# A change to a kernel

A Trainium2 kernel in Tile for eight cores. Each change is traced through the code before it is run; then its result is given, and at the end why.

## The inputs

From the reference program:

~~~python
kernel_name = 'mk_vit_tower_d1_tok_img1024_r4_361add'
~~~

The reference program's inputs, by name, type and shape, before any split over the cores:

~~~text
x: bfloat16 [16, 1, 1024, 256]
L0_tok_W1: bfloat16 [256, 128]
L0_tok_b1: bfloat16 [128]
L0_tok_W2: bfloat16 [128, 1]
L0_tok_b2: bfloat16 [1]
L0_attn_W_k: bfloat16 [256, 256]
L0_attn_W_v: bfloat16 [256, 256]
L0_attn_W_q: bfloat16 [256, 256]
L0_ffn_W1: bfloat16 [8, 1024, 256]
L0_ffn_b1: bfloat16 [8, 1024]
L0_ffn_W2: bfloat16 [8, 256, 1024]
L0_ffn_b2: bfloat16 [8, 256]
~~~

## The kernel

This version passes the check below.

~~~python
import concourse.bass as bass
import concourse.tile as tile
from concourse import mybir
from concourse.libnrt import PhysicalAddress, get_dma_mask_from_physical, logical_to_physical_core_id
from concourse.masks import make_identity
F32 = mybir.dt.float32
BF = mybir.dt.bfloat16
AF = mybir.ActivationFunctionType
OP = mybir.AluOpType
ET = mybir.EngineType
T = 16
D = 256
NH = 16
HW = 1024
def input_shard_spec():
    c = ("core_a", "core_b", "hbm")
    return {
        "x": (None, None, c, None),
        "L0_ffn_W1": (c, None, None),
        "L0_ffn_b1": (c, None),
        "L0_ffn_W2": (c, None, None),
        "L0_ffn_b2": (c, None),
    }
def kernel(tc, ins, outs):
    nc = tc.nc
    x = ins["x"]
    out = outs[0]
    PE, ACT, DVE, POOL = nc.tensor, nc.scalar, nc.vector, nc.gpsimd
    BATCHES = [(0, 2), (2, 4)] + [(u, u + 1) for u in range(4, T)]
    GROUPS = [(0, 2), (2, 4), (4, 6)] + [(u, u + 1) for u in range(6, T)]
    from contextlib import ExitStack
    with ExitStack() as es:
        es.enter_context(nc.allow_low_precision(reason="bf16 state and activations"))
        cp = es.enter_context(tc.sbuf_pool(name="const", bufs=1))
        sp = es.enter_context(tc.sbuf_pool(name="state", bufs=2))
        wp = es.enter_context(tc.sbuf_pool(name="work", bufs=2))
        xs = cp.tile([128, T, D], BF, name="xs")
        xv = x[:, 0, :, :].rearrange("t b d -> b t d")
        wn = cp.tile([128, 3, 2, D], BF, name="wn")
        w1 = cp.tile([128, 8, D], BF, name="w1")
        w2 = cp.tile([128, 2, 1024], BF, name="w2")
        b1 = cp.tile([128, 8], BF, name="b1")
        b2 = cp.tile([1, D], BF, name="b2")
        def ldx(eng, i):
            eng.dma_start(out=xs[:, 4 * i:4 * i + 4, :], in_=xv[:, 4 * i:4 * i + 4, :])
        def ldw(eng, i):
            nm = ("L0_attn_W_k", "L0_attn_W_q", "L0_attn_W_v")[i]
            eng.dma_start(out=wn[:, i], in_=ins[nm][:, :].rearrange("(c p) d -> p c d", p=128))
        ident = cp.tile([128, 128], BF, name="ident")
        nident = cp.tile([128, 128], BF, name="nident")
        eps = cp.tile([128, 1], F32, name="eps")
        sel = cp.tile([128, 128], BF, name="sel")
        mhalf = cp.tile([128, 4], F32, name="mhalf")
        scr = cp.tile([128, 1], F32, name="scr")
        wT = cp.tile([128, 2, 3 * D], BF, name="wT")
        xT = cp.tile([128, 2, T * 128], BF, name="xT")
        cdiag = cp.tile([128, 128], BF, name="cdiag")
        coff = cp.tile([128, 128], BF, name="coff")
        dg = cp.tile([128, T, 128], BF, name="dg")
        sd = cp.tile([128, T], F32, name="sd")
        wr = cp.tile([128, 2, 3 * D], BF, name="wr")
        qs = cp.tile([128, T, D], BF, name="qs")
        kn = cp.tile([128, T, D], BF, name="kn")
        mr = cp.tile([128, 2 * D], BF, name="mr")
        mg = cp.tile([128, 2 * D], BF, name="mg")
        cg = cp.tile([128, D], BF, name="cg")
        mall = cp.tile([128, 8, 2 * D], BF, name="mall")
        call = cp.tile([128, 8, D], BF, name="call")
        ybuf = cp.tile([128, T, D], BF, name="ybuf")
        recv = cp.tile([128, 7, T, D], BF, name="recv")
        hbuf = cp.tile([128, T, D], BF, name="hbuf")
        st = cp.tile([128, T, 6], F32, name="st")
        mv = cp.tile([128, T, 2], F32, name="mv")
        rs = cp.tile([128, T], F32, name="rs")
        ks = cp.tile([128, T, 32], F32, name="ks")
        st2 = cp.tile([128, T, 6], F32, name="st2")
        mv2 = cp.tile([128, T, 2], F32, name="mv2")
        ve2 = cp.tile([128, T], F32, name="ve2")
        rs2 = cp.tile([128, T], F32, name="rs2")
        w2T = cp.tile([128, 8, D], BF, name="w2T")
        kb = cp.tile([128, T, D], BF, name="kb")
        kr = cp.tile([128, T, 32], BF, name="kr")
        clo = cp.tile([1, D], BF, name="clo")
        groups = [list(range(8))]
        es.enter_context(tc.manual_schedule(engines={ET.PE, ET.Activation, ET.DVE, ET.Pool}))
        for i in range(2):
            nc.sync.dma_start(out=xs[:, 2 * i:2 * i + 2, :], in_=xv[:, 2 * i:2 * i + 2, :])
        ldw(nc.scalar, 0)
        ldx(nc.scalar, 1)
        ldw(nc.sync, 2)
        ldw(nc.sync, 1)
        ldx(nc.sync, 2)
        ldx(nc.sync, 3)
        nc.sync.dma_start(out=w2[:], in_=ins["L0_ffn_W2"][0].rearrange("(c p) o -> p c o", p=128))
        nc.sync.dma_start(out=w1[:], in_=ins["L0_ffn_W1"][0].rearrange("(c p) d -> p c d", p=128))
        nc.sync.dma_start(out=b1[:], in_=ins["L0_ffn_b1"][0].rearrange("(c p) -> p c", p=128))
        nc.sync.dma_start(out=b2[:], in_=ins["L0_ffn_b2"][:, :])
        DVE.memset(eps[:], 1e-5)
        ACT.activation(scr[:], eps[:], AF.Sqrt)
        make_identity(nc, ident[:])
        DVE.tensor_scalar(nident[:], ident[:], -1.0, None, OP.mult)
        POOL.memset(coff[:], -1.0 / D)
        DVE.tensor_tensor(cdiag[:], ident[:], coff[:], OP.add)
        POOL.memset(sel[:], 0.0)
        POOL.memset(sel[0:2, :], 1.0)
        POOL.memset(mhalf[:], -0.5)
        POOL.memset(cg[:], 0.0)
        def rstt(b):
            DVE.scalar_tensor_tensor(ks[:, 4 * b:4 * b + 4, :], sd[:, 4 * b:4 * b + 4].unsqueeze(2).broadcast_to([128, 4, 32]), 1e-6, ks[:, 4 * b:4 * b + 4, :], OP.mult, OP.add)
        def rrec(b, t0=0, t1=4):
            DVE.reciprocal(kr[:, 4 * b + t0:4 * b + t1, :].rearrange("p t n -> p (t n)"), ks[:, 4 * b + t0:4 * b + t1, :].rearrange("p t n -> p (t n)"))
        def recipk(b):
            rstt(b)
            rrec(b)
        def knmul(b):
            DVE.tensor_tensor(
                kn[:, 4 * b:4 * b + 4, :].rearrange("p t (c j n) -> p (t c) j n", c=2, j=8),
                kb[:, 4 * b:4 * b + 4, :].rearrange("p t (c j n) -> p (t c) j n", c=2, j=8),
                kr[:, 4 * b:4 * b + 4, :].rearrange("p t (c n) -> p (t c) n", c=2).unsqueeze(2).broadcast_to([128, 8, 8, NH]),
                OP.mult)
        def diag(t, eng):
            if eng is POOL:
                POOL.tensor_tensor(dg[:, t, :], nident[:], sd[:, t:t + 1].broadcast_to([128, 128]), OP.mult)
            elif eng is ACT:
                ACT.activation(dg[:, t, :], nident[:], AF.Copy, scale=sd[:, t:t + 1])
            else:
                DVE.tensor_scalar(dg[:, t, :], nident[:], sd[:, t:t + 1], None, OP.mult)
        p1 = es.enter_context(tc.psum_pool(name="p1", bufs=1))
        def bank(name):
            return p1.tile([128, 512], F32, name=name)
        rot = {"a": 0, "b": 0}
        ROT = {"a": ("A0", "A1", "z"), "b": ("sqp", "qp", "pt", "dps0")}
        def rbank(r):
            rot[r] += 1
            return bank(ROT[r][(rot[r] - 1) % len(ROT[r])])
        def bfv(t):
            return t[:].bitcast(BF)
        if True:
            POOLSQ = (0, 1, 3, 5)
            ACTSQ = (2, 7)
            pks = {}
            sqs = {}
            wps = {}
            def wtr(m):
                wps[m] = bfv(rbank("a"))[:, 0:512].rearrange("p (a c b) -> p a c b", a=2, c=2)
                for kc in range(2):
                    for c in range(2):
                        PE.transpose(wps[m][:, kc, c, :], wn[:, m, c, kc * 128:(kc + 1) * 128], ident[:])
            def wcp(m, kc, eng):
                o_ = wr[:, kc, m * D:(m + 1) * D].rearrange("p (c j n) -> p c j n", c=2, j=8)
                i_ = wps[m][:, kc].rearrange("p c (n j) -> p c j n", j=8)
                (ACT.copy if eng is ACT else DVE.tensor_copy)(o_, i_)
            def wcen(m):
                p = rbank("b")[:].rearrange("p (a c) -> p a c", a=2)
                for kc in range(2):
                    for k2 in range(2):
                        PE.matmul(p[:, kc, :], (cdiag if k2 == kc else coff)[:], wr[:, k2, m * D:(m + 1) * D], start=k2 == 0, stop=k2 == 1)
                wps[m] = p
            def wfin(m):
                ACT.copy(wT[:, :, m * D:(m + 1) * D], wps[m])
            def m_trans0(nm, u):
                p = bfv(bank(nm)).rearrange("p (u c h i) -> p u c h i", u=2, c=2, h=2)
                for v in range(2):
                    for c in range(2):
                        for hc in range(2):
                            PE.transpose(p[:, v, c, hc, :], w2[:, hc, (2 * (u + v) + c) * 128:(2 * (u + v) + c + 1) * 128], ident[:])
                wps[10 + u] = p
            def m_tcopy(u, eng=None):
                v = u % 2
                (DVE.tensor_copy if eng is DVE else ACT.copy)(w2T[:, 2 * u:2 * u + 2, :].rearrange("p c (h o) -> p c h o", h=2), wps[10 + u - v][:, v])
            def stats(u):
                for t in (2 * u, 2 * u + 1):
                    DVE.bn_stats(st[:, t, :], xs[:, t, :])
            def aggr(u):
                for t in (2 * u, 2 * u + 1):
                    DVE.bn_aggr(mv[:, t, :], st[:, t, :])
            def stdv(b):
                ACT.activation(sd[:, 4 * b:4 * b + 4], mv[:, 4 * b:4 * b + 4, 1], AF.Sqrt, bias=eps[:, 0:1])
            pts0 = {}
            def xtr(u):
                pts0[u] = bfv(rbank("a"))[:, 0:512].rearrange("p (a c b) -> p a c b", a=2, c=2)
                for i in range(2):
                    for kc in range(2):
                        PE.transpose(pts0[u][:, i, kc, :], xs[:, 2 * u + i, kc * 128:(kc + 1) * 128], ident[:])
            def xcp(u, eng):
                o_ = xT[:, :, 2 * u * 128:(2 * u + 2) * 128].rearrange("p k (i b) -> p i k b", i=2)
                (ACT.copy if eng is ACT else DVE.tensor_copy)(o_, pts0[u])
            def kproj(u):
                pk = rbank("b")[:].rearrange("p (a c) -> p a c", a=2)
                for i in range(2):
                    t = 2 * u + i
                    for kc in range(2):
                        PE.matmul(pk[:, i, :], xT[:, kc, t * 128:(t + 1) * 128], wT[:, kc, 0:D], start=kc == 0, stop=kc == 1)
                pks[u] = pk
            def kcopy(u):
                ACT.copy(kb[:, 2 * u:2 * u + 2, :], pks[u])
                sqs[u] = hbuf[:, 2 * u:2 * u + 2, :]
                kv = kb[:, 2 * u:2 * u + 2, :]
                if u in ACTSQ:
                    ACT.activation(sqs[u], pks[u], AF.Square)
                else:
                    if u in POOLSQ:
                        POOL.tensor_tensor(sqs[u], kv, kv, OP.mult)
            def dsq(u):
                kv = kb[:, 2 * u:2 * u + 2, :]
                DVE.tensor_tensor(sqs[u], kv, kv, OP.mult)
            kps = {}
            def kred(b):
                kp = rbank("a")[:, 0:128]
                for i in range(2):
                    sv = sqs[2 * b + i].rearrange("p t (c j n) -> p j t c n", c=2, j=8)
                    for j in range(8):
                        PE.matmul(kp[:, i * 64:(i + 1) * 64].rearrange("p (t c n) -> p t c n", t=2, c=2), ident[:], sv[:, j], start=j == 0 and i == 0, stop=j == 7, skip_group_check=True)
                kps[b] = kp
            def ksqrt(b):
                ACT.activation(ks[:, 4 * b:4 * b + 4, :].rearrange("p t n -> p (t n)"), kps[b], AF.Sqrt)
            warm = bank("dps1")
            def fill2(n):
                w = bank("A0")
                for i in range(n):
                    PE.matmul(w[:, 0:128], ident[:], nident[:], start=True, stop=True, skip_group_check=True)
            def fill(n):
                for i in range(n):
                    PE.matmul(warm[:, 0:128], ident[:], nident[:], start=True, stop=True, skip_group_check=True)
            fill(14)
            xtr(0)
            stats(0)
            xcp(0, DVE)
            wtr(0)
            wcp(0, 0, ACT)
            wcp(0, 1, DVE)
            xtr(1)
            fill(2)
            xcp(1, DVE)
            wcen(0)
            wfin(0)
            aggr(0)
            xtr(2)
            xcp(2, DVE)
            wtr(2)
            wcp(2, 0, ACT)
            wcp(2, 1, ACT)
            kproj(0)
            kcopy(0)
            stats(1)
            for u in range(1, 8):
                if u == 4:
                    aggr(2)
                    aggr(3)
                if u == 5:
                    aggr(4)
                    aggr(5)
                if u + 2 < 8:
                    xtr(u + 2)
                    xcp(u + 2, DVE)
                if u == 2:
                    wtr(1)
                    aggr(1)
                if u == 3:
                    wcen(2)
                    wcp(1, 0, ACT)
                    wcp(1, 1, ACT)
                    stdv(0)
                kproj(u)
                kcopy(u)
                if u == 3:
                    wfin(2)
                    kred(0)
                if u == 4:
                    ksqrt(0)
                    wcen(1)
                    stats(5)
                if u == 5:
                    wfin(1)
                    recipk(0)
                if u <= 3:
                    stats(u + 1)
                if u == 4:
                    for t in (1, 2, 3):
                        diag(t, POOL)
                if u == 6:
                    DVE.reciprocal(rs[:, 0:4], sd[:, 0:4])
                    dsq(4)
                    kred(1)
                    dsq(6)
            knmul(0)
            stdv(1)
            stdv(2)
            ksqrt(1)
            kred(2)
            ksqrt(2)
            kred(3)
            ksqrt(3)
            for t in range(4, 8):
                diag(t, POOL)
        S = [None, None]
        Q = {}
        dps = {}
        def bj(ap):
            return ap.rearrange("p (j n) -> p j n", j=8).unsqueeze(2).broadcast_to([128, 8, 8, NH])
        def v4(ap):
            return ap.rearrange("p (j i n) -> p j i n", j=8, i=8)
        def vproj(t):
            for h in range(2):
                d = bank(f"dps{h}")[:, 0:128]
                for kc in range(2):
                    PE.matmul(d, xT[:, kc, t * 128:(t + 1) * 128], wT[:, kc, 2 * D + h * 128:2 * D + (h + 1) * 128], start=kc == 0, stop=(kc == 1 and t == 0), skip_group_check=True)
                dps[t, h] = d
        qp = {}
        def qproj(u):
            p = bank("qp")[:].rearrange("p (a c) -> p a c", a=2)
            for i in range(2):
                t = 2 * u + i
                for kc in range(2):
                    PE.matmul(p[:, i, :], xT[:, kc, t * 128:(t + 1) * 128], wT[:, kc, D:2 * D], start=kc == 0, stop=kc == 1)
            qp[u] = p
        def qcopy(u):
            for i in range(2):
                t = 2 * u + i
                if u == 0:
                    DVE.tensor_scalar(qs[:, t, :], qp[u][:, i, :], rs[:, t:t + 1], None, OP.mult)
                else:
                    ACT.activation(qs[:, t, :], qp[u][:, i, :], AF.Copy, scale=rs[:, t:t + 1])
        sqp = {}
        sls = {}
        def qred(t, h):
            if h == 0:
                sqp[t] = bank("qp" if t == T - 1 else "sqp")[:, 0:D]
            for j in range(8):
                PE.matmul(sqp[t][:, h * 128:(h + 1) * 128], ident[:], Q[t, h][:, j * 128:(j + 1) * 128], start=(h == 0 and j == 0), stop=j == 7, skip_group_check=True)
        def sqv(t):
            return sqp[t].rearrange("p (c i n) -> p c i n", c=2, i=8)
        def silu_a(t):
            sl = wp.tile([128, D], BF, name="sl")
            ACT.activation(sl[:].rearrange("p (c n i) -> p c i n", c=2, i=8), sqv(t), AF.Silu)
            sls[t] = [sl]
        def silu_b(t):
            sc = wp.tile([128, D], BF, name="sc")
            ACT.copy(sc[:].rearrange("p (c n i) -> p c i n", c=2, i=8), sqv(t))
            sls[t].append(sc)
        def silu(t):
            silu_a(t)
            silu_b(t)
        os_ = {}
        def post_o(t):
            os_[t] = wp.tile([128, D], BF, name="o")
            DVE.tensor_tensor(os_[t][:], sls[t][0][:], sls[t][1][:], OP.mult)
        def post_h(t):
            DVE.tensor_tensor(hbuf[:, t, :], os_[t][:], xs[:, t, :], OP.add)
        def post_s(t):
            DVE.bn_stats(st2[:, t, :], hbuf[:, t, :])
        def post_a(t):
            DVE.bn_aggr(mv2[:, t, :], st2[:, t, :])
        def group_of(t):
            for (a, b) in GROUPS:
                if a <= t < b:
                    return a, b
        def post_v(t):
            a, b = group_of(t)
            if t == b - 1:
                DVE.tensor_scalar(ve2[:, a:b], mv2[:, a:b, 1], 1e-5, None, OP.add)
                power(a, b)
        def power(a, b):
            POOL.tensor_tensor(rs2[:, a:b], ve2[:, a:b], mhalf[:, 0:b - a], OP.pow)
        def power4(b):
            POOL.tensor_tensor(rs[:, 4 * b:4 * b + 4], sd[:, 4 * b:4 * b + 4], mhalf[:], OP.pow)
        hns = {}
        pts = {}
        hTs = {}
        zs = {}
        def hnorm(t, eng):
            hn = wp.tile([128, 128], BF, name="hn", bufs=4)
            if eng is DVE:
                DVE.tensor_scalar(hn[:], ident[:], rs2[:, t:t + 1], None, OP.mult)
            else:
                ACT.activation(hn[:], ident[:], AF.Copy, scale=rs2[:, t:t + 1])
            hns[t] = hn
        def htrans(us, nm="pt"):
            pt = bank(nm)[:].rearrange("p (a k b) -> p a k b", a=2, k=2)
            for i, u in enumerate(us):
                for kc in range(2):
                    PE.matmul(pt[:, i, kc, :], hbuf[:, u, kc * 128:(kc + 1) * 128], hns[u][:], start=(i == 0 and kc == 0), stop=True, skip_group_check=True)
            pts[us[0]] = pt
        def hcopy(us, eng=None):
            n = len(us)
            hT = wp.tile([128, 2, 2, 128], BF, name="hT")
            (DVE.tensor_copy if eng is DVE else ACT.copy)(hT[:, 0:n], pts[us[0]][:, 0:n])
            for i, u in enumerate(us):
                hTs[u] = hT[:, i]
        def zmm(us, nm="z"):
            zb = bank(nm)
            for i, u in enumerate(us):
                g = u // 2
                z = zb[:, i * D:(i + 1) * D]
                PE.matmul(z, ident[:], hbuf[:, u, :], start=True, stop=False)
                PE.matmul(z, sel[:], call[:, g, :], start=False, stop=False)
                for kc in range(2):
                    PE.matmul(z, hTs[u][:, kc, :], mall[:, g, kc * D:(kc + 1) * D], start=False, stop=kc == 1)
            zs[us[0]] = zb
        def ycopy(us, eng=None):
            n = len(us)
            (DVE.tensor_copy if eng is DVE else ACT.copy)(ybuf[:, us[0]:us[0] + n, :].rearrange("p t d -> p (t d)"), zs[us[0]][:, 0:n * D])
        P = {}
        U = {}
        dd = {}
        A = {}
        def mulP(t, h):
            P[h] = wp.tile([128, HW], BF, name=f"P{h}", bufs=1)
            for c in range(2):
                r = slice(c * 512, (c + 1) * 512)
                k = kn[:, t, h * 128 + c * 64:h * 128 + (c + 1) * 64].rearrange("p (j n) -> p j n", j=4).unsqueeze(2).broadcast_to([128, 4, 8, NH])
                DVE.tensor_tensor(P[h][:, r].rearrange("p (j i n) -> p j i n", j=4, i=8), S[h][:, r].rearrange("p (j i n) -> p j i n", j=4, i=8), k, OP.mult)
        def red(t, h):
            for j in range(8):
                PE.matmul(dps[t, h], dg[:, t, :], P[h][:, j * 128:(j + 1) * 128], start=False, stop=j == 7, skip_group_check=True)
        def delta(t, h):
            dd[h] = wp.tile([128, 128], BF, name=f"d{h}")
            if t == 0:
                DVE.tensor_scalar(dd[h][:], dps[t, h], rs[:, t:t + 1], None, OP.mult)
            else:
                ACT.activation(dd[h][:], dps[t, h], AF.Copy, scale=rs[:, t:t + 1])
        def mulU(t, h):
            U[h] = wp.tile([128, HW], BF, name=f"U{h}")
            DVE.tensor_tensor(
                v4(U[h][:]), dd[h][:].rearrange("p (i n) -> p i n", i=8).unsqueeze(1).broadcast_to([128, 8, 8, NH]),
                bj(kn[:, t, h * 128:(h + 1) * 128]), OP.mult)
        def addS():
            for c in range(2):
                A[0, c] = bank(f"A{c}")
                PE.matmul(A[0, c][:], ident[:], S[0][:, c * 512:(c + 1) * 512], start=True, stop=False)
        def addU():
            for c in range(2):
                PE.matmul(A[0, c][:], ident[:], U[0][:, c * 512:(c + 1) * 512], start=False, stop=True)
        def addV():
            A[1] = wp.tile([128, HW], BF, name="A1")
            DVE.tensor_tensor(A[1][:], S[1][:], U[1][:], OP.add)
        def tanh(t, h):
            Sn = sp.tile([128, HW], BF, name=f"S{h}", bufs=3)
            if t == 0:
                ACT.activation(Sn[:], U[h][:], AF.Tanh)
            elif h == 0:
                for c in range(2):
                    ACT.activation(Sn[:, c * 512:(c + 1) * 512], A[0, c][:], AF.Tanh)
            else:
                for c in range(2):
                    ACT.activation(Sn[:, c * 512:(c + 1) * 512], A[1][:, c * 512:(c + 1) * 512], AF.Tanh)
            S[h] = Ss[t, h] = Sn
        Ss = {}
        def mulQ(t, h, eng):
            Q[t, h] = wp.tile([128, HW], BF, name=f"Q{h}", bufs=3)
            eng.tensor_tensor(v4(Q[t, h][:]), v4(Ss[t, h][:]), bj(qs[:, t, h * 128:(h + 1) * 128]), OP.mult)
        mp = {}
        def m_mm(hc, c0, c1):
            if hc not in mp:
                mp.setdefault("m", bank("z") if "m" not in mp else mp["m"])
                mp[hc] = mp["m"][:, hc * D:(hc + 1) * D]
            for c in range(c0, c1):
                PE.matmul(mp[hc], w1[:, c, hc * 128:(hc + 1) * 128], w2T[:, c, :], start=(c == 0 and hc == 0), stop=c == 7, skip_group_check=True)
        def m_copy():
            ACT.copy(mr[:], mp["m"][:])
        def m_cen():
            mp["c"] = bank("z")
            for kc in range(2):
                for k2 in range(2):
                    PE.matmul(mp["c"][:, kc * D:(kc + 1) * D], (cdiag if k2 == kc else coff)[:], mr[:, k2 * D:(k2 + 1) * D], start=k2 == 0, stop=k2 == 1)
        def m_fin():
            ACT.copy(mg[:], mp["c"][:])
        def m_bias():
            mp["b"] = bank("pt")[0:1, 0:D]
            for c in range(8):
                PE.matmul(mp["b"], b1[:, c:c + 1], w2T[:, c, :], start=c == 0, stop=False)
            PE.matmul(mp["b"], ident[0:1, 0:1], b2[:], start=False, stop=True)
        def m_bhi():
            ACT.copy(cg[0:1, :], mp["b"])
        def m_blo():
            DVE.tensor_tensor(clo[:], mp["b"], cg[0:1, :], OP.subtract)
            nc.sync.dma_start(out=cg[1:2, :], in_=clo[:])
        with tc.collective(replica_groups=groups, shared_outs=[mall[:], call[:], recv[:]], sems=2 + len(BATCHES)) as cc:
            def m_send(i):
                dst, src = ((mall, mg), (call, cg))[i]
                cc.remote_dma_broadcast_einops(dst[:], src[:], remote_sem=cc.sems[i], repeat="R p f -> S p R f")
                cc.wait_inc(cc.sems[i], 16, acquire=[dst[:]])
            def send(bi):
                t0, t1 = BATCHES[bi]
                sem = cc.sems[2 + bi]
                for arm in tc.SwitchCoreId([ET.Pool, ET.SP], n=256):
                    rank = arm.logical % 8
                    node = arm.node_id_4
                    base = arm.logical - rank
                    phys = [logical_to_physical_core_id(base + r, node) for r in range(8)]
                    if rank != 0:
                        dst = PhysicalAddress.from_phys(phys[0])
                        cc.remote_dma(
                            recv[:, rank - 1, t0:t1, :], ybuf[:, t0:t1, :], remote_sem=sem,
                            pid=dst.pnc, routing_id=dst.rid,
                            dma_engine_mask=get_dma_mask_from_physical(phys[rank], phys[0]))
                    else:
                        ov = out[t0:t1].rearrange("t b d -> b t d")
                        nc.sync.dma_start(out=ov[0:128], in_=ybuf[:, t0:t1, :])
                        inc = sum(bin(get_dma_mask_from_physical(phys[r], phys[0])).count("1") for r in range(1, 8))
                        cc.wait_inc(sem, inc, acquire=[recv[:, :, t0:t1, :]])
                        for t in range(t0, t1):
                            nc.sync.dma_start(out=out[t, 128:].rearrange("(r p) d -> p r d", p=128), in_=recv[:, :, t, :])
            done = [0]
            QDVE = (0, 9, 13)
            def do_y(us, eng=None):
                ycopy(us, eng)
                for u in us:
                    if u == BATCHES[done[0]][1] - 1:
                        send(done[0])
                        done[0] += 1
            def hstep(u):
                return u + 5 if u <= 4 else u + 4
            def m_all(f, *a):
                return lambda: f(*a)
            EARLY_ACT = {
                1: [m_all(m_tcopy, 3)],
                2: [m_all(m_copy)],
                3: [m_all(m_fin)],
                4: [m_all(m_bhi)],
            }
            EARLY_PE = {
                0: [m_all(m_mm, 0, 0, 4), m_all(m_mm, 1, 0, 4)],
                1: [m_all(m_mm, 0, 4, 8), m_all(m_mm, 1, 4, 8)],
                2: [m_all(m_cen)],
                3: [m_all(m_bias)],
            }
            def stat1(t):
                DVE.bn_stats(st[:, t, :], xs[:, t, :])
            def stat_end():
                for u in (6, 7):
                    aggr(u)
                DVE.tensor_scalar(sd[:, 12:16], mv[:, 12:16, 1], 1e-5, None, OP.add)
            def sd3():
                DVE.tensor_tensor(sd[:, 12:16], sd[:, 12:16], rs[:, 12:16], OP.mult)
            EXTRA = {
                1: [m_all(recipk, 1)],
                2: [m_all(knmul, 1)],
                3: [m_all(rstt, 2), m_all(rrec, 2, 0, 2)],
                4: [m_all(rrec, 2, 2, 4)],
                5: [m_all(stat1, 12), m_all(stat1, 13)],
                6: [m_all(knmul, 2)],
                7: [m_all(stat1, 14), m_all(stat1, 15), m_all(stat_end)],
                8: [m_all(sd3)],
                9: [m_all(rstt, 3), m_all(rrec, 3, 0, 2)],
                10: [m_all(rrec, 3, 2, 4)],
                11: [m_all(knmul, 3)],
            }
            ADIAG = {3: 8, 4: 9, 5: 10, 6: 11, 9: 12, 10: 13, 11: 14, 12: 15}
            vproj(0)
            qproj(0)
            m_trans0("pt", 2)
            m_trans0("z", 0)
            for t in range(T):
                last = t == T - 1
                hns_t, hcs_t, zs_t = [[u for u in range(T) if hstep(u) == t - d] for d in (0, 1, 2)]
                if t > 0:
                    mulP(t, 0)
                    red(t, 0)
                if hcs_t:
                    htrans(hcs_t)
                if t > 0:
                    mulP(t, 1)
                    red(t, 1)
                if zs_t:
                    zmm(zs_t)
                if last:
                    mulQ(14, 1, POOL)
                if t >= 2:
                    silu_a(t - 2)
                if t == 0:
                    ACT.activation(scr[:], eps[:], AF.Silu)
                delta(t, 0)
                if t >= 2:
                    silu_b(t - 2)
                if hcs_t:
                    hcopy(hcs_t)
                delta(t, 1)
                for f in EXTRA.get(t, ()):
                    f()
                if t >= 3:
                    post_s(t - 3)
                mulU(t, 0)
                if t >= 3:
                    post_a(t - 3)
                if t >= 2:
                    post_o(t - 2)
                mulU(t, 1)
                if t >= 2:
                    post_h(t - 2)
                if t >= 3:
                    post_v(t - 3)
                if t > 0:
                    addU()
                    addV()
                if t - 1 in QDVE:
                    mulQ(t - 1, 1, DVE)
                if last:
                    post_s(13)
                if t == 0:
                    m_tcopy(0, DVE)
                    m_tcopy(1, DVE)
                    qcopy(0)
                    DVE.reciprocal(rs[:, 4:12], sd[:, 4:12])
                for f in EARLY_ACT.get(t, ()):
                    f()
                if t == 4:
                    m_blo()
                tanh(t, 0)
                if zs_t:
                    do_y(zs_t)
                for u in hns_t:
                    hnorm(u, ACT)
                if t in ADIAG:
                    diag(ADIAG[t], ACT)
                if t % 2 == 1 and not last:
                    qcopy((t + 1) // 2)
                tanh(t, 1)
                if t == 0:
                    m_tcopy(2)
                if t in (3, 5):
                    m_send({3: 0, 5: 1}[t])
                if not last:
                    mulQ(t, 0, POOL)
                    if t not in QDVE and t != 14:
                        mulQ(t, 1, POOL)
                if t == 7:
                    power4(3)
                if last:
                    zmm(hcs_t)
                if t + 1 < T:
                    vproj(t + 1)
                if t % 2 == 0 and t < 14:
                    qproj((t + 2) // 2)
                if 1 <= t and not last:
                    qred(t - 1, 0)
                    qred(t - 1, 1)
                for f in EARLY_PE.get(t, ()):
                    f()
                if not last:
                    addS()
            qred(14, 0)
            htrans([11])
            post_a(13)
            post_v(13)
            do_y([10])
            mulQ(15, 0, DVE)
            hcopy([11])
            qred(14, 1)
            zmm([11], "A0")
            silu(14)
            mulQ(15, 1, DVE)
            hnorm(12, DVE)
            qred(15, 0)
            htrans([12], "A1")
            hcopy([12])
            do_y([11])
            qred(15, 1)
            hnorm(13, DVE)
            post_o(14)
            post_h(14)
            zmm([12], "pt")
            silu(15)
            htrans([13], "dps0")
            post_s(14)
            post_o(15)
            post_a(14)
            hcopy([13])
            post_h(15)
            post_v(14)
            zmm([13], "z")
            do_y([12])
            post_s(15)
            do_y([13])
            post_a(15)
            hnorm(14, DVE)
            post_v(15)
            htrans([14], "dps1")
            hcopy([14])
            zmm([14], "sqp")
            do_y([14])
            hnorm(15, DVE)
            htrans([15], "A0")
            hcopy([15])
            zmm([15], "A1")
            do_y([15])
~~~

## The check

Each version is built for the chip and then run in the instruction-level simulator with its race detector on. The run must end, and the outputs must be finite and agree with the reference within bounds. A version can fail by a data race, a semaphore race, a deadlock, NaN or inf, wrong values, a read of memory that it has not written, or a refusal by the build. The simulator fills memory that was never written with NaN and refuses most reads of bytes that still belong to an earlier tile. Tile gives a tile its slot at its first write; tiles of one tag take their slots in the order in which the code first writes them, while other ready work may be reordered; a deadlock over slots is found when the kernel is built.

## Change 1, to the kernel above

~~~diff
--- before.py
+++ after.py
@@ -446,9 +446,12 @@
                     ACT.activation(Sn[:, c * 512:(c + 1) * 512], A[1][:, c * 512:(c + 1) * 512], AF.Tanh)
             S[h] = Ss[t, h] = Sn
         Ss = {}
-        def mulQ(t, h, eng):
-            Q[t, h] = wp.tile([128, HW], BF, name=f"Q{h}", bufs=3)
-            eng.tensor_tensor(v4(Q[t, h][:]), v4(Ss[t, h][:]), bj(qs[:, t, h * 128:(h + 1) * 128]), OP.mult)
+        def mulQ(t, h, eng, j0=0, j1=8):
+            if (t, h) not in Q:
+                Q[t, h] = wp.tile([128, HW], BF, name=f"Q{h}", bufs=3)
+            k = qs[:, t, h * 128 + j0 * 16:h * 128 + j1 * 16].rearrange("p (j n) -> p j n", n=NH).unsqueeze(2).broadcast_to([128, j1 - j0, 8, NH])
+            r = slice(j0 * 128, j1 * 128)
+            eng.tensor_tensor(Q[t, h][:, r].rearrange("p (j i n) -> p j i n", i=8, n=NH), Ss[t, h][:, r].rearrange("p (j i n) -> p j i n", i=8, n=NH), k, OP.mult)
         mp = {}
         def m_mm(hc, c0, c1):
             if hc not in mp:
@@ -502,7 +505,8 @@
                         for t in range(t0, t1):
                             nc.sync.dma_start(out=out[t, 128:].rearrange("(r p) d -> p r d", p=128), in_=recv[:, :, t, :])
             done = [0]
-            QDVE = (0, 9, 13)
+            QDVE = (0,)
+            QSPL = range(6, 14)
             def do_y(us, eng=None):
                 ycopy(us, eng)
                 for u in us:
@@ -541,8 +545,7 @@
                 5: [m_all(stat1, 12), m_all(stat1, 13)],
                 6: [m_all(knmul, 2)],
                 7: [m_all(stat1, 14), m_all(stat1, 15), m_all(stat_end)],
-                8: [m_all(sd3)],
-                9: [m_all(rstt, 3), m_all(rrec, 3, 0, 2)],
+                9: [m_all(sd3), m_all(rstt, 3), m_all(rrec, 3, 0, 2)],
                 10: [m_all(rrec, 3, 2, 4)],
                 11: [m_all(knmul, 3)],
             }
@@ -557,39 +560,46 @@
                 if t > 0:
                     mulP(t, 0)
                     red(t, 0)
+                if t >= 3:
+                    post_s(t - 3)
                 if hcs_t:
                     htrans(hcs_t)
+                if zs_t:
+                    zmm(zs_t)
+                if t % 2 == 1 and 3 <= t <= 13:
+                    qproj((t + 1) // 2)
                 if t > 0:
                     mulP(t, 1)
                     red(t, 1)
-                if zs_t:
-                    zmm(zs_t)
+                    addS()
                 if last:
                     mulQ(14, 1, POOL)
-                if t >= 2:
-                    silu_a(t - 2)
                 if t == 0:
                     ACT.activation(scr[:], eps[:], AF.Silu)
                 delta(t, 0)
                 if t >= 2:
-                    silu_b(t - 2)
+                    silu(t - 2)
                 if hcs_t:
                     hcopy(hcs_t)
                 delta(t, 1)
+                if zs_t:
+                    do_y(zs_t)
+                for u in hns_t:
+                    hnorm(u, ACT)
+                if t - 1 in QSPL:
+                    mulQ(t - 1, 1, DVE, 6, 8)
                 for f in EXTRA.get(t, ()):
                     f()
-                if t >= 3:
-                    post_s(t - 3)
                 mulU(t, 0)
                 if t >= 3:
                     post_a(t - 3)
                 if t >= 2:
                     post_o(t - 2)
+                if t >= 3:
+                    post_v(t - 3)
                 mulU(t, 1)
                 if t >= 2:
                     post_h(t - 2)
-                if t >= 3:
-                    post_v(t - 3)
                 if t > 0:
                     addU()
                     addV()
@@ -606,15 +616,11 @@
                     f()
                 if t == 4:
                     m_blo()
-                tanh(t, 0)
-                if zs_t:
-                    do_y(zs_t)
-                for u in hns_t:
-                    hnorm(u, ACT)
                 if t in ADIAG:
                     diag(ADIAG[t], ACT)
-                if t % 2 == 1 and not last:
-                    qcopy((t + 1) // 2)
+                if t > 0 and t % 2 == 0 and not last:
+                    qcopy(t // 2)
+                tanh(t, 0)
                 tanh(t, 1)
                 if t == 0:
                     m_tcopy(2)
@@ -622,7 +628,9 @@
                     m_send({3: 0, 5: 1}[t])
                 if not last:
                     mulQ(t, 0, POOL)
-                    if t not in QDVE and t != 14:
+                    if t in QSPL:
+                        mulQ(t, 1, POOL, 0, 6)
+                    elif t not in QDVE and t != 14:
                         mulQ(t, 1, POOL)
                 if t == 7:
                     power4(3)
@@ -630,15 +638,13 @@
                     zmm(hcs_t)
                 if t + 1 < T:
                     vproj(t + 1)
-                if t % 2 == 0 and t < 14:
-                    qproj((t + 2) // 2)
+                if t == 0:
+                    qproj(1)
                 if 1 <= t and not last:
                     qred(t - 1, 0)
                     qred(t - 1, 1)
                 for f in EARLY_PE.get(t, ()):
                     f()
-                if not last:
-                    addS()
             qred(14, 0)
             htrans([11])
             post_a(13)
~~~

### Trace

1. Hunks, in order.
- `mulQ` gains `j0, j1`. It reuses `Q[t, h]` if present, and slices `Q`, `Ss` and `qs` to j-blocks (tags `Q0`, `Q1`, bufs=3).
- `QDVE` shrinks to `(0,)`; `QSPL = range(6, 14)` is new.
- `sd3` moves from trip 8 to trip 9 (`sd[:, 12:16]`).
- `post_s`, `zmm(zs_t)`, `qproj` and `addS` move around the two `red` calls (banks z, qp, A0, A1).
- `silu_a` and `silu_b` merge after `delta(t, 0)`; `do_y` and `hnorm` move up; a DVE `mulQ` on blocks 6..8 is added; `post_v` moves before `mulU(t, 1)`.
- `qcopy` moves from odd to even trips, before `tanh(t, 0)`.
- Pool does blocks 0..6 for t in `QSPL`.
- `qproj(1)` stays at t=0; the old `qproj` and `addS` at the loop end go.

2. Shapes of `mulQ`. For t=6, h=1, Pool: `qs[:, 6, 128:224]` is 96 wide, giving [128,6,16] and broadcast [128,6,8,16]. `r` is 0:768, and 768 = 6·8·16. DVE: `qs[:, 6, 224:256]` gives [128,2,8,16], `r` = 768:1024. With defaults, `h*128+0` to `h*128+128` equals the old slice. All operands are BF in SBUF starting at partition 0, so Pool touches no PSUM and the two DVE inputs share a quadrant.

3. Is each half of each Q written once before its read? t=0: Pool h=0; `t - 1 in QDVE` at trip 1 does h=1. t=1..5: Pool whole. t=6..13: Pool 0..6 at trip t, DVE 6..8 at trip t+1 via `if t - 1 in QSPL`. t=14: h=0 in the loop, h=1 under `if last`. t=15: DVE after the loop. `qred(t-1, 1)` stands near the end of trip t, after the DVE piece; for t=13 the piece is at trip 14 and `qred(13, 1)` also at trip 14. Every block is covered.

4. Can DVE write blocks 6..8 while PE still reads the slot's older tile? `Q[9,1]` reuses the slot of `Q[6,1]`, read by `qred(6,1)` at trip 7. The DVE piece for 9 runs at trip 10 and reads `Ss[9,1]`, produced by ACT `tanh(9, 1)`. ACT is strict FIFO, as the Trainium skill's tensor-engine page states for ACT/DVE, and ACT ran `silu(6)` at trip 8, which reads `sqp[6]` after that `qred`. So even apart from the tile's own release, a chain of waits separates them. The DVE and Pool pieces are disjoint columns.

5. Could Pool's slot request for Q1 stall in a cycle? `Q[t,1]` needs `qred(t-3, 1)`, on PE at trip t-2. That needs Pool's and DVE's pieces of t-3, issued by trip t-2. Nothing there waits for trip t.

6. `qproj`/`qcopy`. qproj: u=1 at t=0; u=2 at t=3; u=7 at t=13, from `(t + 1) // 2`. qcopy: u=0 at t=0, u=1 at t=2, u=2 at t=4, u=7 at t=14. So bank qp alternates produce and consume: `qproj(2)` at 3 waits for `qcopy(1)` at 2; `qproj(1)` waits for DVE's `qcopy(0)`, issued earlier in trip 0. First consumers: `mulQ(2, 0)` comes after `qcopy(1)` in trip 2, `mulQ(14, 0)` after `qcopy(7)`. `rs[4:12]` comes from trip 0, `rs[12:16]` from `power4(3)` at trip 7, before `qcopy(6)` at 12. `qred(15, 0)` takes qp after `qcopy(7)`.

7. `sd3`. `stat_end` writes variance+eps into `sd[12:16]` at trip 7, `power4(3)` reads it on Pool, and `sd3` at 9 multiplies by `rs`. The next readers are `rstt(3)`, following in the same list, and `diag(12, ACT)`, later in trip 9. No reader of `sd[12:16]` stands in trip 8.

8. `addS`. Formerly the end of trip t for t=0..14; now inside `if t > 0` for t=1..15. There `S[0]` is still the `tanh(t-1, 0)` tile, rebound only later in the trip. The banks A0/A1 need `tanh(t-1, 0)` on ACT, already queued. `addU()` follows it in the same trip. The accumulation pair stays `start=True` then `start=False`, with no other matmul on A0/A1 between. At the tail, `zmm([11], "A0")` comes after `tanh(15, 0)`.

9. `zmm(zs_t)` and `do_y`. At t=7, u=0: `hcopy([0])` ran at trip 6, so `hTs` exists; `mall` and `call` were sent at 3 and 5. Bank z was last used by `m_cen`, released by `m_fin` at 3. At t=11, `[4, 5]` writes both halves; the second `start=True` clears only bits, and the first half is finished. At t=15, `do_y([9])` empties z on ACT before `zmm([10])` claims it. `red(t, 1)` accumulates in dps1, a different bank. Batches still go out in u order, so `done` matches.

10. Does the earlier send on Pool close a loop? Pool at trip t now holds send, power, mulQ. The send needs `ycopy`, on ACT after `delta(t, 1)`, which needs `red(t, 1)` on PE and `mulP(t, 1)` on DVE, plus `silu(t-2)` whose Q pieces Pool queued at trip t-2. None needs Pool work behind the send. Rank 0 waits on other ranks, whose sends need nothing from rank 0 after the `m_send` exchanges.

11. `hnorm` earlier. It needs `rs2`: t=5, u=0: `power(0, 2)` at trip 4. t=7, u=2: trip 6. t=9, u=4 and 5: trip 8. t=15, u=11: trip 14. All lie in the previous trip, so moving up within a trip is covered. `hn` has four slots and at most two new tiles a trip, read by `htrans` next trip.

12. `post_s(t - 3)` at the top: `post_h(t-3)` ran in trip t-1. At t=15 it handles 12, and `post_s(13)` stays after `post_h(13)`. `post_v` still follows `post_a`, on values already written.

13. `silu` after `delta(t, 0)`: `sqp[t-2]` was filled at trip t-1. `qred(t-1, 0)` at the end of trip t needs that bank, and ACT reaches both reads without needing that `qred`. `post_o(t-2)` follows. No stall.

14. Weighing. No fault was found in order, slots, banks or coverage. The riskiest new access is the DVE write of Q1 columns 768:1024 one trip after Pool's part; it is closed by `qred(t - 1, 1)` standing after `mulQ(t - 1, 1, DVE, 6, 8)` in the same trip and by the chain in step 4. The version is expected to pass.

Verdict before the run: it passes the check (chance of passing: 88 in 100).

### Result

The version passed the check.

## Why change 1 passed

A near version deadlocked:

~~~text
concourse.bass_interp.DeadlockException: Deadlock detected!
Tile qp_612 (needed by I-613, InstMatmult from kernel.py::315) is waiting for a slot of tag 'qp' (without tag= or offset=, a tile's tag is its name) of pool 'p1' (bufs=1); all of that tag's slots are held by qp_503.
If the tiles on a line above must be live at the same time, raise bufs= for their tag or give some of them another tag.
Core 0, ins I-614, InstMatmult from kernel.py::315 deadlocked waiting for instruction I-613, InstMatmult from kernel.py::315 to start in instruction I-614
[cut]
~~~

From that version to this one:

~~~diff
--- before.py
+++ after.py
@@ -567,6 +567,6 @@
                 if zs_t:
                     zmm(zs_t)
-                if t % 2 == 0 and 2 <= t < 14:
-                    qproj((t + 2) // 2)
+                if t % 2 == 1 and 3 <= t <= 13:
+                    qproj((t + 1) // 2)
                 if t > 0:
                     mulP(t, 1)
~~~

The near version broke at the single slot of `qp`. From u = 1 on, `qproj(u)` claims it, and only `qcopy(u - 1)` frees it. `qcopy(t // 2)` runs on ACT in even trips from trip 2 on, behind `delta(t, 1)`. That delta needs `red(t, 1)`, which PE issues after the new `qproj` place.

The line `if t % 2 == 1 and 3 <= t <= 13:` puts `qproj(2)` in trip 3, after trip 2 has held `qcopy(1)`. Likewise `qproj(7)` in trip 13 follows `qcopy(6)` in trip 12.

The near version had `if t % 2 == 0 and 2 <= t < 14:`, so `qproj(2)` came in trip 2. PE stops there for the slot. `red(2, 1)` stands behind it, `delta(2, 1)` waits for that red, and `qcopy(1)` stands behind the delta on ACT. This fits the message: `qp_612` waits for the slot "held by qp_503". `qp_503` is likely the tile of `qproj(1)`, and I-613 likely the first matmul of `qproj(2)`; the message names neither.

The rule is that a `bufs=1` tag must be released by work that does not stand behind the new claim. The message shows the slot rule. The order comes from the code, which lists PE and Activation in `tc.manual_schedule`.

On a chip. No chip run of this version is shown, and a pass in the simulator leaves that open.

The trace in hindsight. The forecast was right. Step 6 decided it: "`qproj(2)` at 3 waits for `qcopy(1)` at 2" is the exact order that the near version lacked. The step did not add that `qcopy` stands behind `delta(t, 1)`, which makes a claim ahead of `red(t, 1)` in the same trip fatal, and step 14 ranked a different access as riskiest.

Recounted: (13+1)//2 = 7, `qcopy(6)` in trip 12, and z claimed in trip 7 after `hcopy([0])` in trip 6. The pass settles the slot doubts of steps 8, 9 and 13 and, for the simulator only, the send order of step 10. No step rested on left-out lines.

To carry over. When a producer into a `bufs=1` PSUM tag moves earlier on PE, find the reader that frees the slot and check that nothing ahead of that reader on its engine needs PE work standing behind the moved producer.
